# Start-up ordering of the bias rows moved onto the store and add semaphores, with every wait on those two renumbered

A Trainium2 kernel in raw Bass, reviewed for correctness before it was run.

## The reference

~~~python
import numpy as np
import jax
import jax.numpy as jnp
def _softmax(x, axis=-1):
    return jax.nn.softmax(x, axis=axis)
def _gelu(x):
    return jax.nn.gelu(x, approximate=True)
def _silu(x):
    return jax.nn.silu(x)
def _sigmoid(x):
    return jax.nn.sigmoid(x)
def _layernorm(x, axis=-1, eps=1e-5):
    m = jnp.mean(x, axis=axis, keepdims=True)
    v = jnp.var(x, axis=axis, keepdims=True)
    return (x - m) / jnp.sqrt(v + eps)
def _scatter_add(tgt, idx, src, axis=0):
    return tgt.at[idx].add(src)
def _segment_sum(src, seg, n):
    return jax.ops.segment_sum(src, seg, n)
kernel_name = 'mk_conv_seq_d1_conv_nhwc768_a02469'
def setup_inputs(seed: int = 0):
    np.random.seed(seed)
    _w = jnp.asarray
    def _rec_inputs():
        import jax
        import jax.numpy as jnp
        _gk = jax.random.key(seed)
        x = -4.65e-05 + 0.9999 * jax.random.normal(jax.random.fold_in(_gk, 1), (4, 128, 128, 768), jnp.float32)
        return x
    x = _rec_inputs()
    def _L0_conv_setup():
        import jax, jax.numpy as jnp
        import numpy as np
        NUM_HEADS = 8
        HIDDEN_SIZE = 768
        BLOCK = HIDDEN_SIZE // NUM_HEADS
        FACTOR = 1
        LAMBDA = 0.01
        FRACTION = 1.0
        SCALE = 0.02
        def softshrink(x, lambd):
            return jnp.where(x > lambd, x - lambd, jnp.where(x < -lambd, x + lambd, jnp.zeros_like(x)))
        key = jax.random.key(seed)
        k = jax.random.split(key, 5)
        B, H, W = (4, 128, 128)
        x = jax.random.normal(k[0], (B, H, W, HIDDEN_SIZE), dtype=jnp.float32)
        w1 = SCALE * jax.random.normal(k[1], (2, NUM_HEADS, BLOCK, BLOCK * FACTOR), dtype=jnp.float32)
        b1 = SCALE * jax.random.normal(k[2], (2, NUM_HEADS, BLOCK * FACTOR), dtype=jnp.float32)
        w2 = SCALE * jax.random.normal(k[3], (2, NUM_HEADS, BLOCK * FACTOR, BLOCK), dtype=jnp.float32)
        b2 = SCALE * jax.random.normal(k[4], (2, NUM_HEADS, BLOCK), dtype=jnp.float32)
        return {'x': x, 'w1': w1, 'b1': b1, 'w2': w2, 'b2': b2}
    _L0_conv_all = _L0_conv_setup()
    _L0_conv_in = {k: v for k, v in _L0_conv_all.items() if k in ('w1', 'b1', 'w2', 'b2', )}
    del _L0_conv_all
    return {
        "x": x,
        "L0_conv_w1": _L0_conv_in["w1"],
        "L0_conv_b1": _L0_conv_in["b1"],
        "L0_conv_w2": _L0_conv_in["w2"],
        "L0_conv_b2": _L0_conv_in["b2"],
    }
def reference(x, L0_conv_w1, L0_conv_b1, L0_conv_w2, L0_conv_b2):
    import jax
    import jax.numpy as jnp
    def _L0_conv_ref(x, w1, b1, w2, b2):
        import jax, jax.numpy as jnp
        import numpy as np
        NUM_HEADS = 8
        HIDDEN_SIZE = 768
        BLOCK = HIDDEN_SIZE // NUM_HEADS
        FACTOR = 1
        LAMBDA = 0.01
        FRACTION = 1.0
        SCALE = 0.02
        def softshrink(x, lambd):
            return jnp.where(x > lambd, x - lambd, jnp.where(x < -lambd, x + lambd, jnp.zeros_like(x)))
        bias = x
        dtype = x.dtype
        xf32 = x.astype(jnp.float32)
        B, H, W, C = x.shape
        xs = jnp.fft.rfft2(xf32, axes=(1, 2))
        Wm = W // 2 + 1
        xs = xs.reshape(B, H, Wm, NUM_HEADS, BLOCK)
        total_modes = H // 2 + 1
        kept = int(total_modes * FRACTION)
        lo, hi = (total_modes - kept, min(total_modes + kept, H))
        wk = min(kept, Wm)
        xr = jnp.real(xs[:, lo:hi, :wk])
        xi = jnp.imag(xs[:, lo:hi, :wk])
        o1r = jax.nn.relu(jnp.einsum('bxyhi,hio->bxyho', xr, w1[0]) - jnp.einsum('bxyhi,hio->bxyho', xi, w1[1]) + b1[0])
        o1i = jax.nn.relu(jnp.einsum('bxyhi,hio->bxyho', xi, w1[0]) + jnp.einsum('bxyhi,hio->bxyho', xr, w1[1]) + b1[1])
        o2r = jnp.einsum('bxyho,hoi->bxyhi', o1r, w2[0]) - jnp.einsum('bxyho,hoi->bxyhi', o1i, w2[1]) + b2[0]
        o2i = jnp.einsum('bxyho,hoi->bxyhi', o1i, w2[0]) + jnp.einsum('bxyho,hoi->bxyhi', o1r, w2[1]) + b2[1]
        zr = jnp.zeros((B, H, Wm, NUM_HEADS, BLOCK), dtype=jnp.float32).at[:, lo:hi, :wk].set(o2r)
        zi = jnp.zeros((B, H, Wm, NUM_HEADS, BLOCK), dtype=jnp.float32).at[:, lo:hi, :wk].set(o2i)
        out_c = softshrink(zr, LAMBDA) + 1j * softshrink(zi, LAMBDA)
        out_c = out_c.reshape(B, H, Wm, C)
        out = jnp.fft.irfft2(out_c, s=(H, W), axes=(1, 2))
        return out.astype(dtype) + bias
    def _gn(v, G=32, eps=1e-5):
        B_, H_, W_, C_ = v.shape
        g = v.reshape(B_, H_, W_, G, C_ // G)
        m = jnp.mean(g, axis=(1, 2, 4), keepdims=True)
        s = jnp.var(g, axis=(1, 2, 4), keepdims=True)
        return ((g - m) / jnp.sqrt(s + eps)).reshape(v.shape)
    def _ln_c(v, eps=1e-6):
        m = jnp.mean(v, axis=-1, keepdims=True)
        s = jnp.var(v, axis=-1, keepdims=True)
        return (v - m) / jnp.sqrt(s + eps)
    def _ln_t(v, eps=1e-5):
        m = jnp.mean(v, axis=-1, keepdims=True)
        s = jnp.var(v, axis=-1, keepdims=True)
        return (v - m) / jnp.sqrt(s + eps)
    def _to_tokens(v):
        B_, H_, W_, C_ = v.shape
        return v.reshape(B_, H_ * W_, C_)
    def _from_tokens(t, like):
        return t.reshape(like.shape)
    x = _L0_conv_ref(x, L0_conv_w1, L0_conv_b1, L0_conv_w2, L0_conv_b2)
    return x
_drawn_inputs = setup_inputs
def setup_inputs(seed=0):
    import zlib
    import numpy as np
    out = dict(_drawn_inputs(seed))
    spreads = {}
    factors = {'L0_conv_b1': 200.0, 'L0_conv_b2': 200.0}
    for name, (base, spread) in spreads.items():
        noise = np.random.default_rng([zlib.crc32(name.encode()), seed]).standard_normal(out[name].shape)
        drawn = base * np.exp(spread * noise) if base else spread * noise
        out[name] = jnp.asarray(drawn.astype(out[name].dtype))
    for name, factor in factors.items():
        out[name] = (out[name] * factor).astype(out[name].dtype)
    return out
~~~

## The kernel before

This version passed the check below.

~~~python
import concourse.bass as bass
from concourse import mybir
from contextlib import ExitStack
def fourier_mixer_kernel(nc, x, w1, b1, w2, b2, f_w, f_h, g_h, g_w, mirror, turn, out):
    F32 = mybir.dt.float32
    ALU = mybir.AluOpType
    ACT = mybir.ActivationFunctionType
    IMAGES, H, W, CHANNELS = x.shape
    HEADS, C = w1.shape[1], w1.shape[2]
    P = 128
    assert H == W == P
    HALF = P // 2
    LAMBDA = 0.01
    NCOS, NSIN = HALF + 1, HALF - 1
    GC = 4
    GROUPS = C // GC
    A_BANKS = 4
    CK = 4
    CHUNKS = [[0, HALF]] + [list(range(k, min(k + CK, HALF))) for k in range(1, HALF, CK)]
    NCH = len(CHUNKS)
    DK = 2
    MERGED = 1
    BANKS_OF = [[(0, 0, DK)]]
    for ks in CHUNKS[1:]:
        BANKS_OF.append([(1 + sum(map(len, BANKS_OF)) + i, k, min(DK, len(ks) - k))
                         for i, k in enumerate(range(0, len(ks), DK))])
    NB = 1 + sum(map(len, BANKS_OF))
    assert NB % 2 == 0
    LOADS = 4
    HL = H // LOADS
    PAIRS = HEADS // 2
    with ExitStack() as ctx:
        def sb(name, shape, dt=F32):
            return ctx.enter_context(nc.sbuf_tensor(name, shape, dt))
        def sem(name):
            return ctx.enter_context(nc.semaphore(name))
        tile = [sb(f"tile{s}", [P, H, C]) for s in range(2)]
        spec = sb("spec", [P, P + HALF, C])
        real_z = sb("real_z", [P, 2, 2, C])
        xr = [sb(f"xr{i}", [C, CK, P]) for i in range(2)]
        xi = [sb(f"xi{i}", [C, CK, P]) for i in range(2)]
        o_r = [sb(f"o_r{i}", [C + 1, CK, P]) for i in range(2)]
        o_i = [sb(f"o_i{i}", [C, CK, P]) for i in range(2)]
        above = [sb(f"above{i}", [P, 2, DK * C]) for i in range(2)]
        u = [sb(f"u{i}", [P, GC, H]) for i in range(2)]
        w1t = [sb(f"w1t{s}", [C, 3, C]) for s in range(2)]
        w2a = [sb(f"w2a{s}", [C + 1, 2, C]) for s in range(2)]
        w2b = [sb(f"w2b{s}", [C, 2, C]) for s in range(2)]
        b1t = [sb(f"b1t{s}", [C, 2]) for s in range(2)]
        fw = sb("fw", [P, P])
        fh = sb("fh", [P, P])
        gh = sb("gh", [P, P])
        gw = sb("gw", [P, P])
        mir = sb("mir", [P, 3, P])
        sgn = sb("sgn", [P, 2])
        low = sb("low", [P, 1])
        minus = sb("minus", [C, C])
        ones = sb("ones", [P, DK + 1, C])
        bank = [ctx.enter_context(nc.psum_tensor(f"bank{i}", [P, 512], F32)) for i in range(8)]
        b_bank = bank[0:4]
        c_bank = bank[4:6]
        d_bank = bank[6:8]
        consts_in = sem("consts_in")
        set_once = sem("set_once")
        bias_rows_set = sem("bias_rows_set")
        x_loaded = [sem(f"x_loaded{s}") for s in range(2)]
        x_stored = [sem(f"x_stored{s}") for s in range(2)]
        w_loaded = [sem(f"w_loaded{s}") for s in range(2)]
        w_ready = [sem(f"w_ready{s}") for s in range(2)]
        a_done = sem("a_done")
        y_ready = sem("y_ready")
        b_done = sem("b_done")
        b_copied = sem("b_copied")
        x_ready = sem("x_ready")
        c_done = sem("c_done")
        o_ready = sem("o_ready")
        d_done = sem("d_done")
        above_ready = sem("above_ready")
        z_ready = sem("z_ready")
        z_doubled = sem("z_doubled")
        e_done = sem("e_done")
        e_copied = sem("e_copied")
        u_ready = sem("u_ready")
        f_done = sem("f_done")
        added = sem("added")
        x_v = x.rearrange("b h w (g s c) -> b g s w h c", s=2, c=C)
        out_v = out.rearrange("b h w (g s c) -> b g s w h c", s=2, c=C)
        w1_v = w1.rearrange("r (g s) i o -> g s i r o", s=2)
        b1_v = b1.rearrange("r (g s) o -> g s o r", s=2)
        w2_v = w2.rearrange("r (g s) i o -> g s r i o", s=2)
        b2_v = b2.rearrange("r (g s) (a o) -> g s a r o", s=2, a=1)
        W_DMAS = 6
        block = ctx.enter_context(nc.Block())
        @block.sync
        def _(sp):
            for dst, src in ((fw, f_w), (fh, f_h), (gh, g_h), (gw, g_w), (mir, mirror), (sgn, turn)):
                sp.dma_start(dst[:], src).then_inc(consts_in, 16)
            with sp.Fori(0, IMAGES) as b:
                with sp.Fori(0, PAIRS) as g:
                    t = b * PAIRS + g
                    for s in range(2):
                        sp.wait_ge(x_stored[s], t * (16 * LOADS))
                        for q in range(LOADS):
                            sp.dma_start(tile[s][:, q * HL:(q + 1) * HL, :],
                                         x_v[b, g, s, :, q * HL:(q + 1) * HL, :]).then_inc(x_loaded[s], 16)
                        sp.dma_start(w1t[s][:, 0:2, :], w1_v[g, s]).then_inc(w_loaded[s], 16)
                        sp.dma_start(b1t[s][:], b1_v[g, s], allow_slow_non_contiguous=True).then_inc(w_loaded[s], 16)
                        for r in range(2):
                            sp.dma_start(w2a[s][0:C, r, :], w2_v[g, s, r]).then_inc(w_loaded[s], 16)
                        sp.dma_start(w2b[s][:, 1, :], w2_v[g, s, 0]).then_inc(w_loaded[s], 16)
                        sp.dma_start(w2a[s][C:C + 1, :, :], b2_v[g, s]).then_inc(w_loaded[s], 16)
        @block.gpsimd
        def _(pool):
            nc.gpsimd.memset(low[:], -LAMBDA)
            nc.gpsimd.memset(minus[:], -1.0)
            nc.gpsimd.memset(ones[:], 1.0).then_inc(set_once, 1)
            pool.wait_ge(set_once, 1)
            with pool.Fori(0, IMAGES * PAIRS) as t:
                for s in range(2):
                    pool.wait_ge(w_loaded[s], (t + 1) * (16 * W_DMAS))
                    nc.gpsimd.tensor_tensor(w1t[s][:, 2, :], w1t[s][:, 1, :], minus[:], ALU.mult)
                    nc.gpsimd.tensor_tensor(w2b[s][:, 0, :], w2a[s][0:C, 1, :], minus[:],
                                            ALU.mult).then_inc(w_ready[s], 1)
                    for k in range(1, NCH):
                        for j, k0, m in BANKS_OF[k]:
                            ky = CHUNKS[k][k0]
                            if j == MERGED + 1:
                                ky, m = 0, m + 1
                            pool.wait_ge(z_ready, (t * 2 + s) * NB + (j + 1))
                            real = spec[:, ky:ky + m, :]
                            last = nc.gpsimd.tensor_tensor(spec[:, P + ky:P + ky + m, :], real,
                                                           ones[:, 0:m, :], ALU.mult)
                    last.then_inc(z_doubled, 1)
        @block.tensor
        def _(pe):
            def stage_a(n, s):
                for g in range(GROUPS):
                    if g >= A_BANKS:
                        pe.wait_ge(y_ready, n * GROUPS + (g - A_BANKS + 1))
                    for c in range(GC):
                        last = nc.tensor.matmul(b_bank[g % A_BANKS][:, c * P:(c + 1) * P],
                                                tile[s][:, :, g * GC + c], fw[:], start=True, stop=True)
                    last.then_inc(a_done, 1)
            def stage_b(n, s, k):
                if k == 0:
                    pe.wait_ge(y_ready, (n + 1) * GROUPS)
                if k >= 2:
                    pe.wait_ge(x_ready, n * NCH + (k - 1))
                re, im = b_bank[2 * (k % 2)], b_bank[2 * (k % 2) + 1]
                for i, ky in enumerate(CHUNKS[k]):
                    last = nc.tensor.matmul(re[0:C, i * P:(i + 1) * P], spec[:, ky, :], fh[:],
                                            start=True, stop=True)
                    if k:
                        last = nc.tensor.matmul(im[0:C, i * P:(i + 1) * P], spec[:, HALF + ky, :], fh[:],
                                                start=True, stop=True)
                last.then_inc(b_done, 1)
            def stage_c(n, s, k):
                pe.wait_ge(x_ready, n * NCH + (k + 1))
                if k:
                    pe.wait_ge(o_ready, n * NCH + k)
                m = len(CHUNKS[k])
                r, i = xr[k % 2][:, 0:m, :], xi[k % 2][:, 0:m, :]
                W1 = w1t[s]
                for o, (a, b) in zip(c_bank, (((0, r), (2, i)), ((0, i), (1, r)))):
                    nc.tensor.matmul(o[0:C, 0:m * P], W1[:, a[0], :], a[1], start=True, stop=False)
                    last = nc.tensor.matmul(o[0:C, 0:m * P], W1[:, b[0], :], b[1], start=False, stop=True)
                last.then_inc(c_done, 1)
            def stage_d(n, s, k):
                pe.wait_ge(o_ready, n * NCH + (k + 1))
                for j, k0, m in BANKS_OF[k]:
                    if j >= 2:
                        pe.wait_ge(z_ready, n * NB + (j - 1))
                    else:
                        pe.wait_ge(added, n * GROUPS)
                    o = d_bank[j % 2][:, 0:2 * m * C].rearrange("p (r k c) -> p k r c", r=2, c=C)
                    for i in range(m):
                        nc.tensor.matmul(o[:, i], o_r[k % 2][:, k0 + i, :], w2a[s][:], start=True, stop=False)
                        last = nc.tensor.matmul(o[:, i], o_i[k % 2][:, k0 + i, :], w2b[s][:],
                                                start=False, stop=True)
                    last.then_inc(d_done, 1)
            def merge_real(n):
                pe.wait_ge(z_ready, n * NB + 1)
                o = d_bank[MERGED % 2]
                pe.wait_ge(added, n * GROUPS)
                even, odd, minus_odd = mir[:, 0, :], mir[:, 1, :], mir[:, 2, :]
                nc.tensor.matmul(o[:, 0:C], even, real_z[:, 0, 0, :], start=True, stop=False)
                nc.tensor.matmul(o[:, 0:C], minus_odd, real_z[:, 1, 1, :], start=False, stop=True)
                nc.tensor.matmul(o[:, C:2 * C], even, real_z[:, 0, 1, :], start=True, stop=False)
                nc.tensor.matmul(o[:, C:2 * C], odd, real_z[:, 1, 0, :], start=False,
                                 stop=True).then_inc(d_done, 1)
            def stage_e(n, g):
                if g == 0:
                    pe.wait_ge(z_ready, (n + 1) * NB)
                    pe.wait_ge(z_doubled, n + 1)
                if g >= 2:
                    pe.wait_ge(u_ready, n * GROUPS + (g - 1))
                o = c_bank[g % 2][:, :].rearrange("p (c h) -> p c h", c=GC)
                for c in range(GC):
                    nc.tensor.matmul(o[:, c, 0:NCOS], spec[:, 0:P, g * GC + c], gh[:, 0:NCOS],
                                     start=True, stop=True)
                    last = nc.tensor.matmul(o[:, c, NCOS:P], spec[:, HALF:, g * GC + c], gh[:, NCOS:P],
                                            start=True, stop=True)
                last.then_inc(e_done, 1)
            def stage_f(n, g):
                pe.wait_ge(u_ready, n * GROUPS + (g + 1))
                if g >= 2:
                    pe.wait_ge(added, n * GROUPS + (g - 1))
                nc.tensor.matmul(d_bank[g % 2][:, :], gw[:], u[g % 2][:], start=True,
                                 stop=True).then_inc(f_done, 1)
            pe.wait_ge(consts_in, 16 * 6)
            pe.wait_ge(bias_rows_set, 1)
            with pe.Fori(0, IMAGES * PAIRS) as t:
                for s in range(2):
                    n = t * 2 + s
                    pe.wait_ge(x_loaded[s], (t + 1) * (16 * LOADS))
                    stage_a(n, s)
                    pe.wait_ge(w_ready[s], t + 1)
                    for k in range(-2, NCH):
                        if k + 2 < NCH:
                            stage_b(n, s, k + 2)
                        if 0 <= k + 1 < NCH:
                            stage_c(n, s, k + 1)
                        if k == 1:
                            merge_real(n)
                        if k >= 0:
                            stage_d(n, s, k)
                    for g in range(-2, GROUPS):
                        if g >= 0:
                            stage_f(n, g)
                        if g + 2 < GROUPS:
                            stage_e(n, g + 2)
        @block.scalar
        def _(act):
            def copy_y(n, g):
                act.wait_ge(a_done, n * GROUPS + (g + 1))
                nc.scalar.activation(spec[:, 0:P, g * GC:(g + 1) * GC].rearrange("p k c -> p c k"),
                                     b_bank[g % A_BANKS][:, :].rearrange("p (c k) -> p c k", c=GC),
                                     ACT.Copy).then_inc(y_ready, 1)
            def copy_b(n, k):
                act.wait_ge(b_done, n * NCH + (k + 1))
                m = len(CHUNKS[k])
                r, i = xr[k % 2][:, 0:m, :], xi[k % 2][:, 0:m, :]
                re, im = (b_bank[2 * (k % 2) + j][0:C, 0:m * P].rearrange("c (k m) -> c k m", k=m)
                          for j in range(2))
                nc.scalar.activation(r[:, :, 0:NCOS], re[:, :, 0:NCOS], ACT.Copy)
                if k:
                    nc.scalar.activation(i[:, :, 0:NCOS], im[:, :, 0:NCOS], ACT.Copy).then_inc(b_copied, 1)
                else:
                    nc.scalar.activation(r[:, :, NCOS:P], re[:, :, 1:HALF], ACT.Copy)
                    nc.scalar.activation(i[:, :, NCOS:P], re[:, :, NCOS:P], ACT.Copy).then_inc(b_copied, 1)
            def relu(n, s, k):
                act.wait_ge(c_done, n * NCH + (k + 1))
                m = len(CHUNKS[k])
                for j, o in enumerate((o_r, o_i)):
                    last = nc.scalar.activation(o[k % 2][0:C, 0:m, :], c_bank[j][0:C, 0:m * P], ACT.Relu,
                                                bias=b1t[s][:, j:j + 1])
                last.then_inc(o_ready, 1)
            def shrink_above(n, k):
                for j, _, m in BANKS_OF[k]:
                    act.wait_ge(d_done, n * NB + (j + 1))
                    nc.scalar.activation(above[j % 2][:, :, 0:m * C], d_bank[j % 2][:, 0:2 * m * C], ACT.Relu,
                                         bias=low[:]).then_inc(above_ready, 1)
            def copy_e(n, g):
                act.wait_ge(e_done, n * GROUPS + (g + 1))
                if g >= 2:
                    act.wait_ge(f_done, n * GROUPS + (g - 1))
                nc.scalar.activation(u[g % 2][:, :, 0:NCOS],
                                     c_bank[g % 2][:, :].rearrange("p (c h) -> p c h", c=GC)[:, :, 0:NCOS],
                                     ACT.Copy).then_inc(e_copied, 1)
            act.wait_ge(set_once, 1)
            with act.Fori(0, IMAGES) as b:
                with act.Fori(0, PAIRS) as p:
                    t = b * PAIRS + p
                    for s in range(2):
                        n = t * 2 + s
                        for g in range(GROUPS):
                            copy_y(n, g)
                        act.wait_ge(w_loaded[s], (t + 1) * (16 * W_DMAS))
                        for k in range(-2, NCH):
                            if k + 2 < NCH:
                                copy_b(n, k + 2)
                            if 0 <= k + 1 < NCH:
                                relu(n, s, k + 1)
                            if k >= 0:
                                shrink_above(n, k)
                        for g in range(GROUPS):
                            copy_e(n, g)
                        act.wait_ge(added, (n + 1) * GROUPS)
                        for q in range(LOADS):
                            act.dma_start(out_v[b, p, s, :, q * HL:(q + 1) * HL, :],
                                          tile[s][:, q * HL:(q + 1) * HL, :]).then_inc(x_stored[s], 16)
            for s in range(2):
                act.wait_ge(x_stored[s], 16 * LOADS * IMAGES * PAIRS)
        @block.vector
        def _(dve):
            def combine_b(n, k):
                dve.wait_ge(b_copied, n * NCH + (k + 1))
                m = len(CHUNKS[k])
                r, i = xr[k % 2][:, 0:m, :], xi[k % 2][:, 0:m, :]
                re, im = (b_bank[2 * (k % 2) + j][0:C, 0:m * P].rearrange("c (k m) -> c k m", k=m)
                          for j in range(2))
                plus, minus, sin = slice(1, HALF), slice(NCOS, P), slice(NCOS, P)
                if k == 0:
                    nc.vector.memset(i[:, :, 0:NCOS:HALF], 0.0)
                    nc.vector.tensor_scalar(i[:, :, plus], re[:, :, sin], -1.0, None,
                                            ALU.mult).then_inc(x_ready, 1)
                    return
                nc.vector.tensor_tensor(r[:, :, minus], r[:, :, plus], im[:, :, sin], ALU.subtract)
                nc.vector.tensor_tensor(i[:, :, minus], i[:, :, plus], re[:, :, sin], ALU.add)
                nc.vector.tensor_tensor(r[:, :, plus], r[:, :, plus], im[:, :, sin], ALU.add)
                nc.vector.tensor_tensor(i[:, :, plus], i[:, :, plus], re[:, :, sin],
                                        ALU.subtract).then_inc(x_ready, 1)
            def shrink(n, k):
                for i, (j, k0, m) in enumerate(BANKS_OF[k]):
                    dve.wait_ge(above_ready, n * (NB - 1) + (j + 1 if j == 0 else j))
                    if k == 0:
                        dst = real_z[:, :, :, :].rearrange("p r k c -> p r (k c)")
                    else:
                        ky = CHUNKS[k][k0]
                        dst = spec[:, 0:P, :].rearrange("p (r k) c -> p r (k c)", r=2)[:, :, ky * C:(ky + m) * C]
                    nc.vector.scalar_tensor_tensor(
                        dst, d_bank[j % 2][:, 0:2 * m * C].rearrange("p (r c) -> p r c", r=2), LAMBDA,
                        above[j % 2][:, :, 0:m * C], ALU.add, ALU.min).then_inc(z_ready, 1)
            def copy_merged(n):
                dve.wait_ge(d_done, n * NB + (MERGED + 1))
                nc.vector.tensor_copy(spec[:, 0:P:HALF, :],
                                      d_bank[MERGED % 2][:, 0:2 * C].rearrange("p (r c) -> p r c", r=2)
                                      ).then_inc(z_ready, 1)
            def combine_e(n, g):
                dve.wait_ge(e_copied, n * GROUPS + (g + 1))
                o = u[g % 2]
                sin = c_bank[g % 2][:, :].rearrange("p (c h) -> p c h", c=GC)[:, :, NCOS:P]
                nc.vector.scalar_tensor_tensor(o[:, :, P - 1:HALF:-1], sin, sgn[:, 1:2], o[:, :, 1:HALF],
                                               ALU.mult, ALU.add)
                nc.vector.scalar_tensor_tensor(o[:, :, 1:HALF], sin, sgn[:, 0:1], o[:, :, 1:HALF],
                                               ALU.mult, ALU.add).then_inc(u_ready, 1)
            def add_x(n, s, g):
                dve.wait_ge(f_done, n * GROUPS + (g + 1))
                dst = tile[s][:, :, g * GC:(g + 1) * GC].rearrange("p h c -> p c h")
                nc.vector.tensor_tensor(dst, dst, d_bank[g % 2][:, :].rearrange("p (c h) -> p c h", c=GC),
                                        ALU.add).then_inc(added, 1)
            for i in range(2):
                last = nc.vector.memset(o_r[i][C:C + 1, :, :], 1.0)
            last.then_inc(bias_rows_set, 1)
            dve.wait_ge(consts_in, 16 * 6)
            with dve.Fori(0, IMAGES * PAIRS) as t:
                for s in range(2):
                    n = t * 2 + s
                    for k in range(-2, NCH):
                        if k + 2 < NCH:
                            combine_b(n, k + 2)
                        if k == 1:
                            copy_merged(n)
                        if k >= 0:
                            shrink(n, k)
                    for g in range(-2, GROUPS):
                        if g >= 0:
                            add_x(n, s, g)
                        if g + 2 < GROUPS:
                            combine_e(n, g + 2)
_INS = ["x", "L0_conv_w1", "L0_conv_b1", "L0_conv_w2", "L0_conv_b2"]
def _tables(p):
    import numpy as np
    half = p // 2
    angle = 2 * np.pi * (np.outer(np.arange(p), np.arange(half + 1)) % p) / p
    cos, sin = np.cos(angle), np.sin(angle)
    kx = np.concatenate([np.arange(half + 1), -np.arange(1, half)])
    f_w = np.concatenate([cos[:, :half + 1], -sin[:, 1:half]], 1)
    f_h = np.concatenate([cos, sin[:, 1:half]], 1)
    back = 2 * np.pi * (np.outer(kx, np.arange(half + 1)) % p) / p
    g_h = np.concatenate([np.cos(back), np.sin(back)[:, 1:half]], 1)
    g_w = 2 * f_w.T / p ** 2
    g_w[0] /= 2
    g_w[half] /= 2
    partner = np.array([list(kx % p).index((-k) % p) for k in kx])
    same, swap = np.eye(p), np.eye(p)[partner]
    even, odd = (same + swap) / 2, (same - swap) / 2
    mirror = np.stack([even, odd.T, -odd.T], 1)
    turn = np.ones((p, 2))
    turn[:half, 0] = -1
    turn[half:, 1] = -1
    return {k: np.ascontiguousarray(v, np.float32) for k, v in
            dict(f_w=f_w, f_h=f_h, g_h=g_h, g_w=g_w, mirror=mirror, turn=turn).items()}
def kernel(**inputs):
    import numpy as _np
    import concourse.bacc as _bacc
    from concourse import mybir as _mybir
    from concourse.bass_utils import run_bass_kernel_spmd as _run
    nc = _bacc.Bacc("TRN2", target_bir_lowering=False, num_devices=1)
    arrays, args = {}, []
    for name in _INS:
        arrays[f"in_{name}_dram"] = _np.ascontiguousarray(inputs[name])
    for name, a in _tables(128).items():
        arrays[f"const_{name}_dram"] = a
    for name, a in arrays.items():
        args.append(nc.dram_tensor(name, a.shape, _mybir.dt.from_np(a.dtype), kind="ExternalInput").ap())
    shape = inputs["x"].shape
    args.append(nc.dram_tensor("out_0_dram", shape, _mybir.dt.float32, kind="ExternalOutput").ap())
    fourier_mixer_kernel(nc, *args)
    r = _run(nc, [arrays], core_ids=[0])
    return r.results[0]["out_0_dram"]
~~~

## The change

The dedicated start-up semaphore for the constant-one bias rows is dropped. The two Vector memsets that set those rows each give one initial credit to `x_stored[i]`, and a small extra memset of `started` gives one to `added`. Every wait on these semaphores moves up by one, so first-trip waits become real waits for one credit instead of waits for zero. The Tensor engine now learns that the bias rows are set from the first credit on `added`.

~~~diff
--- before.py
+++ after.py
@@ -54,16 +54,16 @@
         mir = sb("mir", [P, 3, P])
         sgn = sb("sgn", [P, 2])
         low = sb("low", [P, 1])
         minus = sb("minus", [C, C])
+        started = sb("started", [P, 1])
         ones = sb("ones", [P, DK + 1, C])
         bank = [ctx.enter_context(nc.psum_tensor(f"bank{i}", [P, 512], F32)) for i in range(8)]
         b_bank = bank[0:4]
         c_bank = bank[4:6]
         d_bank = bank[6:8]
         consts_in = sem("consts_in")
         set_once = sem("set_once")
-        bias_rows_set = sem("bias_rows_set")
         x_loaded = [sem(f"x_loaded{s}") for s in range(2)]
         x_stored = [sem(f"x_stored{s}") for s in range(2)]
         w_loaded = [sem(f"w_loaded{s}") for s in range(2)]
         w_ready = [sem(f"w_ready{s}") for s in range(2)]
@@ -98,9 +98,9 @@
             with sp.Fori(0, IMAGES) as b:
                 with sp.Fori(0, PAIRS) as g:
                     t = b * PAIRS + g
                     for s in range(2):
-                        sp.wait_ge(x_stored[s], t * (16 * LOADS))
+                        sp.wait_ge(x_stored[s], t * (16 * LOADS) + 1)
                         for q in range(LOADS):
                             sp.dma_start(tile[s][:, q * HL:(q + 1) * HL, :],
                                          x_v[b, g, s, :, q * HL:(q + 1) * HL, :]).then_inc(x_loaded[s], 16)
                         sp.dma_start(w1t[s][:, 0:2, :], w1_v[g, s]).then_inc(w_loaded[s], 16)
@@ -170,9 +170,9 @@
                 for j, k0, m in BANKS_OF[k]:
                     if j >= 2:
                         pe.wait_ge(z_ready, n * NB + (j - 1))
                     else:
-                        pe.wait_ge(added, n * GROUPS)
+                        pe.wait_ge(added, n * GROUPS + 1)
                     o = d_bank[j % 2][:, 0:2 * m * C].rearrange("p (r k c) -> p k r c", r=2, c=C)
                     for i in range(m):
                         nc.tensor.matmul(o[:, i], o_r[k % 2][:, k0 + i, :], w2a[s][:], start=True, stop=False)
                         last = nc.tensor.matmul(o[:, i], o_i[k % 2][:, k0 + i, :], w2b[s][:],
@@ -180,9 +180,9 @@
                     last.then_inc(d_done, 1)
             def merge_real(n):
                 pe.wait_ge(z_ready, n * NB + 1)
                 o = d_bank[MERGED % 2]
-                pe.wait_ge(added, n * GROUPS)
+                pe.wait_ge(added, n * GROUPS + 1)
                 even, odd, minus_odd = mir[:, 0, :], mir[:, 1, :], mir[:, 2, :]
                 nc.tensor.matmul(o[:, 0:C], even, real_z[:, 0, 0, :], start=True, stop=False)
                 nc.tensor.matmul(o[:, 0:C], minus_odd, real_z[:, 1, 1, :], start=False, stop=True)
                 nc.tensor.matmul(o[:, C:2 * C], even, real_z[:, 0, 1, :], start=True, stop=False)
@@ -203,13 +203,13 @@
                 last.then_inc(e_done, 1)
             def stage_f(n, g):
                 pe.wait_ge(u_ready, n * GROUPS + (g + 1))
                 if g >= 2:
-                    pe.wait_ge(added, n * GROUPS + (g - 1))
+                    pe.wait_ge(added, n * GROUPS + g)
                 nc.tensor.matmul(d_bank[g % 2][:, :], gw[:], u[g % 2][:], start=True,
                                  stop=True).then_inc(f_done, 1)
             pe.wait_ge(consts_in, 16 * 6)
-            pe.wait_ge(bias_rows_set, 1)
+            pe.wait_ge(added, 1)
             with pe.Fori(0, IMAGES * PAIRS) as t:
                 for s in range(2):
                     n = t * 2 + s
                     pe.wait_ge(x_loaded[s], (t + 1) * (16 * LOADS))
@@ -284,14 +284,14 @@
                             if k >= 0:
                                 shrink_above(n, k)
                         for g in range(GROUPS):
                             copy_e(n, g)
-                        act.wait_ge(added, (n + 1) * GROUPS)
+                        act.wait_ge(added, (n + 1) * GROUPS + 1)
                         for q in range(LOADS):
                             act.dma_start(out_v[b, p, s, :, q * HL:(q + 1) * HL, :],
                                           tile[s][:, q * HL:(q + 1) * HL, :]).then_inc(x_stored[s], 16)
             for s in range(2):
-                act.wait_ge(x_stored[s], 16 * LOADS * IMAGES * PAIRS)
+                act.wait_ge(x_stored[s], 16 * LOADS * IMAGES * PAIRS + 1)
         @block.vector
         def _(dve):
             def combine_b(n, k):
                 dve.wait_ge(b_copied, n * NCH + (k + 1))
@@ -339,10 +339,10 @@
                 dst = tile[s][:, :, g * GC:(g + 1) * GC].rearrange("p h c -> p c h")
                 nc.vector.tensor_tensor(dst, dst, d_bank[g % 2][:, :].rearrange("p (c h) -> p c h", c=GC),
                                         ALU.add).then_inc(added, 1)
             for i in range(2):
-                last = nc.vector.memset(o_r[i][C:C + 1, :, :], 1.0)
-            last.then_inc(bias_rows_set, 1)
+                nc.vector.memset(o_r[i][C:C + 1, :, :], 1.0).then_inc(x_stored[i], 1)
+            nc.vector.memset(started[:], 0.0).then_inc(added, 1)
             dve.wait_ge(consts_in, 16 * 6)
             with dve.Fori(0, IMAGES * PAIRS) as t:
                 for s in range(2):
                     n = t * 2 + s
~~~

## The check

The check is the build for the chip, then a run in the instruction-level simulator with its race detector on. The run must end, and the outputs must be finite and agree with the reference within bounds. The ways it can end:

A. it passes
B. a data race: two accesses to the same memory (SBUF, PSUM or DRAM) that nothing orders, a PSUM bank conflict among them
C. a semaphore race: a wait that different increments can meet, or an increment or clear that is not ordered with a wait and can change what the wait sees
D. deadlock or hang: instructions wait on each other for ever, whether the build finds the cycle, the simulator stops, or the run times out
E. NaN or inf turns up in an output or on the way
F. wrong values: finite, but they differ from the reference by more than the check allows
G. a read of memory that was never written or still holds another tile's data, or an access out of bounds
H. the build refuses the kernel: no space, an operand or instruction that the hardware rules do not allow, or a check of the builder such as low-precision accumulation
I. the chip stops the program with an error

## The review, before the run

**`x_stored[s]` (most at risk: two kinds of writer).**
- The Vector engine adds 1 with `nc.vector.memset(o_r[i][C:C + 1, :, :], 1.0).then_inc(x_stored[i], 1)`. Each pair trip then adds 4 × 16 from the stores on the scalar queue.
- SP waits for `t * (16 * LOADS) + 1`, which is 1, 65, 129, … 961 over 16 trips. The final ACT wait is 16 · 64 + 1 = 1025.
- Before each wait, the increments that can have happened sum exactly to its value. At t = 0 no store can have been issued, because stores follow `added` reaching 25 or more, and that needs this load. At t = 1, 65 needs the credit and all four stores; 64 of DMA alone is not enough.
- The next stores cannot start before SP passes the wait, since they depend on the loads it guards. No partial DMA count can stand in for the credit or for another store.
- The credit is ordered before the first store: memset, then later Vector work, then `added`, then `act.wait_ge(added, (n + 1) * GROUPS + 1)`.

The doubt here is a rule rather than a count. The Trainium skill's "DMA: Bandwidth & Descriptors" advises a dedicated DMA semaphore that is 0 at first use and waited on in multiples of 16. This code breaks that convention. The reason it gives for full counts is that partial counts do not identify landed bytes, and every wait here still demands the complete total. A tool that enforced the convention literally would object; nothing shown says one does.

**`added`.** The Vector engine is the only writer: one credit, then 24 per head block, with n running 0..31.
- `stage_d` (j < 2) and `merge_real` wait for `n * GROUPS + 1`, meaning all earlier adds.
- `stage_f` needs g − 1 adds of this block plus the credit, which is `n * GROUPS + g`. For g = 2 that is one add, the one that frees `d_bank[0]`. This is correct.
- ACT waits for 24(n + 1) + 1, meaning all adds of the block, before storing.
- The last value is 769. No wait on `added` was left at its old number, so PSUM reuse of `d_bank` is unchanged.

**Bias rows.** `o_r[i]` row 96 is written by the two memsets and read by `stage_d`.
- PE passes `pe.wait_ge(added, 1)` only after the `started` memset, third in Vector program order.
- The previous version relied on the same property: the second memset's increment covered the first.
- On the chip, "VectorE: DVE Perf Modes" describes an instruction whose output starts in another quadrant as held until earlier ones finish. `started` begins in quadrant 0, after rows in quadrant 3.
- ACT's `relu` writes partitions 0..95 only, so it does not touch the row.

**Deadlock.** The three Vector memsets come before any Vector wait, so all three credits arrive unconditionally.
- SP issues the constant loads before its first `x_stored` wait.
- PE's start-up waits depend only on those loads and the memset.
- No cycle is added. The exception would be a build pass that removed the memset of the never-read `started`. It carries a semaphore increment, so removal is unlikely.

**Space and operands.** Per-partition SBUF comes to about 207,644 bytes before the change and 4 more after, under the roughly 208 KiB (212,992 bytes) usable. A [128, 1] fp32 memset is legal, and `ones` stays 4-byte aligned.

**Loop expressions.** `t * (16 * LOADS) + 1` and `n * GROUPS + g` have the same form as waits already in the kernel.

**Unchanged and safe.** The data paths through `spec`, `u`, `above`, `xr` and `xi`, the matmul start/stop flags and the numerics are untouched. `started` is never read, so it adds no uninitialised read.

**Least trusted place:** the mixed Vector and DMA increments on `x_stored`. By happens-before, each wait is met by exactly one set of increments, so a race detector that follows ordering should accept it.

Chances: A 77%, B 2%, C 10%, D 3%, E 0.5%, F 1%, G 0.5%, H 5%, I 1%.

Forecast: A.

## The result

The version passed the check.

## Which parts matter

Each of these was run through the same check:

- the change without its part at lines 174 to 184 (from `pe.wait_ge(added, n * GROUPS)`) of the kernel before: passed the check

## Why

The edit replaces one start-up semaphore with three initial credits. It holds because every threshold on `x_stored` and `added` rises by the credit, and the places that matter have no way to be met early.

**`x_stored[s]`.** Each semaphore gets 1 from a bias-row memset and 64 per pair trip from four stores.
- SP's `sp.wait_ge(x_stored[s], t * (16 * LOADS) + 1)` asks for 1, 65, … 961. The final ACT wait asks for 1025.
- Each number is the whole sum that can exist at that point. The next stores depend on the loads that the wait guards.
- The credit comes before any store, because the stores wait for adds made by the same Vector engine later.
- With the old `t * (16 * LOADS)`, the credit would have stood in for one unit of store completion. If the 16 units of a store arrive separately, a load could then overwrite a tile still being read (not run).

**The store wait on `added`.** `act.wait_ge(added, (n + 1) * GROUPS + 1)` is a renumbering with no second guard.
- ACT's last earlier wait in the block, in `copy_e(n, 23)`, is on `f_done` for group 21 and does not cover `add_x(n, s, 23)`.
- At `(n + 1) * GROUPS`, the credit plus 23 adds of the block would pass. The stores could read the last channel group while the Vector engine was still writing it, which is a data race (not run).

**`stage_d` and `merge_real`.** The run without the part at lines 174 to 184 decides these. With both waits at `n * GROUPS` the kernel still passed, so the check does not need their `+ 1`.
- For n ≥ 1, the old number covers all earlier adds except group 23 of the previous block. That add reads `d_bank[1]`.
- In `stage_d` only j = 0 takes this branch. It writes `d_bank[0]`, last read by group 22, which is covered.
- `merge_real` writes `d_bank[1]`, but first waits for `pe.wait_ge(z_ready, n * NB + 1)`. That increment comes from `shrink(n, 0)`, which waited for ACT's `above_ready`. ACT had already passed the full wait on `added` at the end of the previous block.

**`stage_f`.** `n * GROUPS + g` is the exact count: for g = 2, the credit and one add. The wait on `u_ready` probably gives the same order, since `combine_e(n, g)` follows `add_x(n, s, g - 2)` in Vector code order. Whether the old number would pass was not run.

**Bias rows.** `pe.wait_ge(added, 1)` is met first by the `started` memset, which follows both row memsets on one engine. The version before leaned on the same engine order, where the second memset signalled for both. Dropping the `started` credit would hang the kernel: PE waits for `added` before any work, and every add needs PE (not run).

The evidence does not show which of the other renumberings are needed. It also does not show which of the overlapping orders the race detector relied on.

## On a chip

The page "DMA: Bandwidth & Descriptors" says a DMA semaphore should be dedicated, 0 at its first DMA use and waited on in multiples of 16, and here `x_stored[s]` already holds the Vector credit and every wait on it is one above such a multiple; how a chip run takes this is not shown. The bias rows also rest on the third memset's increment covering the first two; the Trainium skill's model of held Vector instructions, which no vendor document describes, supports this through the change of quadrant, but no chip run is shown.

## The review in hindsight

The forecast was right. The deciding step was counting each semaphore as credit plus work: 1, 65, … 961 and 1025 on `x_stored`, and 24 per block plus one on `added`. It then showed that "No partial DMA count can stand in for the credit or for another store", and that the credit is ordered before the first store. This answered the semaphore-race suspicion at the place it trusted least, though the review still left 10% on C.

One step was right, and the extra run adds to it. On PSUM reuse it wrote "No wait on `added` was left at its old number, so PSUM reuse of `d_bank` is unchanged." The conclusion is true and enough for this version; it does not say which renumberings the check depends on. The run with the `stage_d` and `merge_real` waits at their old value passed. The code shows why: j = 0 uses only `d_bank[0]`, and `merge_real` is already behind `z_ready`, whose chain goes through ACT's full wait on `added`. Among the renumbered waits on `added`, separating those with a second order from the one without, ACT's wait before the stores, would have shown where a missed renumbering matters.

## What to carry to other kernels

When an initial credit is added to a semaphore that already counts work, recompute every wait on it as credit plus finished work, including the last wait after the loops. Check that the credit is ordered before the first counted increment, and that no wait can be met with the credit standing in for one missing completion. For each renumbered wait, ask whether another semaphore already gives the same order: here two waits were left one lower and the check still passed. With DMA increments, accept a wait that demands the full count of every DMA that can have been issued so far on that semaphore, and prefer a separate semaphore for the credit, since the chip rule above wants a DMA semaphore to be 0 at its first DMA use.
